# A change to a kernel

A Trainium2 kernel in raw Bass. Each change is traced through the code before it is run; then its result is given, and at the end why.

## The inputs

From the reference program:

~~~python
kernel_name = 'mk_decoder_postln_d1_seqx_r8_d112e0'
~~~

The reference program's inputs, by name, type and shape:

~~~text
x: float32 [4, 256, 128]
ctx_1024: float32 [4, 256, 128]
mask_BxSxS2_if1: int32 [4, 256, 256]
L0_attn_Wq: float32 [128, 128]
L0_attn_Wk: float32 [128, 128]
L0_attn_Wv: float32 [128, 128]
L0_attn_Wo: float32 [128, 128]
L0_attn_b_o: float32 [128]
L0_attn_rel_k_emb: float32 [65, 8]
L0_attn_rel_v_emb: float32 [65, 8]
L0_xattn_Wq: float32 [128, 128]
L0_xattn_bq: float32 [128]
L0_xattn_Wk: float32 [128, 128]
L0_xattn_bk: float32 [128]
L0_xattn_Wv: float32 [128, 128]
L0_xattn_bv: float32 [128]
L0_xattn_Wo: float32 [128, 128]
L0_xattn_bo: float32 [128]
L0_ffn_w1_w: float32 [512, 128]
L0_ffn_w1_s: float32 [512]
L0_ffn_w2_w: float32 [512, 128]
L0_ffn_w2_s: float32 [512]
L0_ffn_h1_w: float32 [512, 512]
L0_ffn_h1_s: float32 [512]
L0_ffn_h2_w: float32 [512, 512]
L0_ffn_h2_s: float32 [512]
L0_ffn_w3_w: float32 [128, 512]
L0_ffn_w3_s: float32 [128]
~~~

## The kernel

This version passes the check below.

~~~python
from contextlib import ExitStack
import concourse.bass as bass
from concourse import mybir
F32 = mybir.dt.float32
BF16 = mybir.dt.bfloat16
I32 = mybir.dt.int32
ALU = mybir.AluOpType
ACT = mybir.ActivationFunctionType
AX = mybir.AxisListType
P = 128
B, S, D = 4, 256, 128
H, DK = 16, 8
G, K4 = 4, 4
PAIRS = H // 2
STACK = [(0, 0), (0, 1), (0, 2), (1, 0), (1, 1), (2, 0)]
SHIFT = len(STACK) * DK
WIDE = 128
TOK = B * S
NT = TOK // P
HID = 512
NO = HID // P
MAX_REL = 32
NREL = 2 * MAX_REL + 1
BLK = 64
WIN = [0, 32, 96, 128]
VWIN = WIN + [(w + P) % S for w in WIN]
EPS = 1e-5
NEG = -1.0e9
HALO = 384
BH = B * H
VC = DK + 1
HI, MID, LO = range(P, P + 3)
def build(nc, x, xT, ctxT, mask, consts, ones, wqT, wkT, wvT, woT, b_o, relk, relv, relv_far,
          xwq, xbq, xwk, xbk, xwv, xbv, xwo, xbo,
          w1, s1, w2, s2, h1, hs, h2, w3, s3, out):
    with ExitStack() as ctx:
        def sb(name, shape, dt=F32, stack=ctx):
            return stack.enter_context(nc.sbuf_tensor(name, shape, dt))
        def sem(name):
            return ctx.enter_context(nc.semaphore(name))
        ps = ctx.enter_context(nc.psum_tensor("ps", [P, 8, 512], F32))
        con = sb("con", [P, P + 8])
        ident = con[:, 0:P]
        x_nat = sb("x_nat", [P, NT, D])
        ctx_sb = sb("ctx_sb", [P, TOK])
        wo_sb = sb("wo_sb", [P, D])
        xw_sb = sb("xw_sb", [P, 4, D])
        rows = sb("rows", [P, 4, D])
        cols = sb("cols", [P, 2 + 4 * NO])
        near = sb("near", [P, S, BH])
        rv = sb("rv", [P, P * DK + WIDE - 2 * DK])
        pvs = sb("pvs", [P, 2, BH, VC])
        half_pow = sb("half_pow", [P, NT])
        mv = sb("mv", [P, 3, NT, 2])
        rstd = sb("rstd", [P, 3, NT])
        stats = sb("stats", [P, NT, 6])
        early = ExitStack()
        xT_sb = sb("xT_sb", [P, B, HALO], stack=early)
        wv_sb = sb("wv_sb", [P, D], stack=early)
        table = sb("table", [P, 2 * P], BF16, stack=early)
        rvfar = sb("rvfar", [P, 4, DK], stack=early)
        q_st = sb("q_st", [P, PAIRS, 2, B, S], BF16, stack=early)
        k_st = sb("k_st", [P, PAIRS, B, 2 * S], BF16, stack=early)
        V_RUN = 2 * B * 2 * H * 2 * VC
        vw = sb("vw", [P, V_RUN + WIDE - 2 * VC], stack=early)
        vw_at = vw[:, 0:V_RUN].rearrange("p (b s f h e d) -> p b s f h e d", b=B, s=2, f=2, h=H, e=2)
        mq = sb("mq", [P, 2, B, H], stack=early)
        mr = sb("mr", [P, 2, B, H], stack=early)
        negm = sb("negm", [P, 2, B, H], stack=early)
        negm_left = sb("negm_left", [P, 2, B, H], stack=early)
        negm_bf = sb("negm_bf", [P, 2, 2, B, H], BF16, stack=early)
        negm_st = sb("negm_st", [P, 2, B, 3 * H], stack=early)
        mt = sb("mt", [3 * H, B, S], BF16, stack=early)
        with ExitStack() as projecting:
            wq_sb = sb("wq_sb", [P, D], stack=projecting)
            wk_sb = sb("wk_sb", [P, D], stack=projecting)
            relraw = sb("relraw", [P, 2 * P], stack=projecting)
            cut_bf = sb("cut_bf", [P, 2, 2 * P], BF16, stack=projecting)
            q_part = sb("q_part", [P, 2, 3, 512], BF16, stack=projecting)
            k_part = sb("k_part", [P, 2, 3, 2, 2, S], BF16, stack=projecting)
        far = sb("far", [P, 2, 512], stack=early)
        early.close()
        mask_sb = sb("mask_sb", [P, NT, S], I32)
        w1_sb = sb("w1_sb", [P, HID])
        w2_sb = sb("w2_sb", [P, HID])
        h1_sb = sb("h1_sb", [P, NO, HID])
        h2_sb = sb("h2_sb", [P, NO, HID])
        w3_sb = sb("w3_sb", [P, NO, D])
        rvo = sb("rvo", [BH, S, DK])
        lsum = sb("lsum", [P, 2, BH])
        num = sb("num", [P, 2, BH, DK])
        catt = sb("catt", [P, 2, BH, DK])
        cattT = sb("cattT", [P, TOK])
        y = sb("y", [P, NT, D])
        xb = sb("xb", [P, NT, D])
        xn = sb("xn", [P, 3, NT, D])
        xnT = sb("xnT", [P, 2, TOK])
        qT = sb("qT", [P, TOK])
        kT = sb("kT", [P, TOK])
        v_nat = sb("v_nat", [P, NT, D])
        keep = sb("keep", [P, NT, S])
        pen = sb("pen", [P, NT, S])
        sc = sb("sc", [P, NT, S])
        smax = sb("smax", [P, NT])
        ssum = sb("ssum", [P, NT])
        srec = sb("srec", [P, NT])
        silu = sb("silu", [P, 2, 512])
        flat = near[:, :, :].rearrange("p i m -> p (i m)")
        full, left = (flat[:, n * 3072:(n + 1) * 3072].rearrange("p (f w t) -> p f w t", f=2, w=3) for n in range(2))
        cut = flat[:, 2 * 3072:2 * 3072 + 5 * 2 * P].rearrange("p (n u) -> p n u", n=5)
        hid = flat[:, 0:3 * NO * TOK].rearrange("p (l o t) -> p l o t", l=3, o=NO)
        rest = 3 * NO * TOK
        pT = flat[:, rest:rest + 2 * TOK].rearrange("p (t j i) -> p t j i", t=NT, j=2)
        cT = flat[:, rest + 2 * TOK:rest + 3 * TOK]
        q_way = nc.dram_tensor("q_way", [len(STACK), D, TOK], BF16, kind="Internal").ap()
        k_way = nc.dram_tensor("k_way", [len(STACK), D, 2 * TOK], BF16, kind="Internal").ap()
        m_way = nc.dram_tensor("m_way", [B, 3, 2, PAIRS, S], BF16, kind="Internal").ap()
        ld_first, ld_mid, ld_late = sem("ld_first"), sem("ld_mid"), sem("ld_late")
        ld_weights = sem("ld_weights")
        proj_ready, full_done, parts_done = sem("proj_ready"), sem("full_done"), sem("parts_done")
        ones_placed, zeros_set = sem("ones_placed"), sem("zeros_set")
        parts_out = [sem(f"parts_out{n}") for n in range(2)]
        stacked = [sem(f"stacked{n}") for n in range(2)]
        dve_step = sem("dve_step")
        ones_set, v_ready = sem("ones_set"), sem("v_ready")
        v_copied = [sem("v_copied_win"), sem("v_copied_far")]
        table_done = sem("table_done")
        rel_ready, rel_copied = sem("rel_ready"), sem("rel_copied")
        nat_ready, nat_read = sem("nat_ready"), sem("nat_read")
        dist_ready, dist_read = sem("dist_ready"), sem("dist_read")
        negm_done, negm_turned, negm_copied = sem("negm_done"), sem("negm_turned"), sem("negm_copied")
        shift_out = [sem(f"shift_out{b}") for b in range(B)]
        shift_placed = [sem(f"shift_placed{b}") for b in range(B)]
        near_ready, far_ready, near_added = sem("near_ready"), sem("far_ready"), sem("near_added")
        exp_near, exp_far = sem("exp_near"), sem("exp_far")
        pv_done, pv_ready, pv_copied = sem("pv_done"), sem("pv_ready"), sem("pv_copied")
        relv_ready, relv_even, relv_odd = sem("relv_ready"), sem("relv_even"), sem("relv_odd")
        relv_turned, catt_done = sem("relv_turned"), sem("catt_done")
        cattT_ready, cattT_copied = sem("cattT_ready"), sem("cattT_copied")
        kT_ready, kT_copied = sem("kT_ready"), sem("kT_copied")
        xv_ready, xv_copied = sem("xv_ready"), sem("xv_copied")
        att_ready, ln_var, ln_rstd = sem("att_ready"), sem("ln_var"), sem("ln_rstd")
        y_done, pool_step = sem("y_done"), sem("pool_step")
        xn_done, xnT_ready, xnT_copied = sem("xn_done"), sem("xnT_ready"), sem("xnT_copied")
        qT_ready, qT_copied = sem("qT_ready"), sem("qT_copied")
        xs_ready, xs_max, xs_exp, xs_norm = sem("xs_ready"), sem("xs_max"), sem("xs_exp"), sem("xs_norm")
        xs_masked = sem("xs_masked")
        pT_ready, pT_copied = sem("pT_ready"), sem("pT_copied")
        cT_ready, cT_copied = sem("cT_ready"), sem("cT_copied")
        gate_ready, silu_done, gate_done = sem("gate_ready"), sem("silu_done"), sem("gate_done")
        mid1_ready, mid1_done = sem("mid1_ready"), sem("mid1_done")
        mid2_ready, mid2_done = sem("mid2_ready"), sem("mid2_done")
        ffn_ready, stored = sem("ffn_ready"), sem("stored")
        N_FIRST, N_MID, N_LATE, N_WEIGHTS = 5, 5, 14, 6
        Q_WAYS = 6
        def heads_of(near, b, half, g):
            return near[:, half * P:(half + 1) * P, :].rearrange("p i (h b) -> p b h i", b=B)[
                :, b, K4 * g:K4 * g + K4, :]
        def units():
            for q in range(B * 2 * G):
                yield q, q // 8, q // G % 2, q % G
        block = ctx.enter_context(nc.Block())
        @block.sync
        def _(sp):
            for dst, src in ((xT_sb, xT), (wq_sb, wqT), (wk_sb, wkT), (con, consts), (relraw, relk)):
                sp.dma_start(dst[:], src).then_inc(ld_first, 16)
            for side in range(2):
                r = side * BLK + SHIFT
                sp.dma_start(k_st[r:(side + 1) * BLK].rearrange("p a b j -> p (a b j)"),
                             ones.partition_broadcast(BLK - SHIFT)).then_inc(ones_placed, 16)
            for dst, src in ((wv_sb[:], wvT), (wo_sb[:], woT),
                             (x_nat[:], x.rearrange("(t p) d -> p t d", p=P)), (rvfar[:], relv_far)):
                sp.dma_start(dst, src).then_inc(ld_mid, 16)
            slide = bass.AP(relv.tensor, 0, [[DK, P], [1, P * DK + WIDE - 2 * DK]])
            sp.dma_start(rv[:], slide).then_inc(ld_mid, 16)
            for half in range(2):
                sp.wait_ge(parts_done, 3 * (half + 1))
                for p, (qp, kp) in enumerate(STACK):
                    sp.dma_start(q_way[p, :, half * 512:(half + 1) * 512],
                                 q_part[:, half, qp, :]).then_inc(parts_out[half], 16)
                    sp.dma_start(k_way[p, :, half * 1024:(half + 1) * 1024],
                                 k_part[:, half, kp].rearrange("p b s j -> p (b s j)")).then_inc(parts_out[half], 16)
                if half == 0:
                    sp.wait_ge(zeros_set, 1)
                sp.wait_ge(parts_out[half], 16 * 2 * Q_WAYS)
                for e in range(2):
                    for p in range(len(STACK)):
                        r = slice(e * BLK + p * DK, e * BLK + (p + 1) * DK)
                        sp.dma_start(q_st[r, :, e, 2 * half:2 * half + 2, :].rearrange("p a b i -> p a (b i)"),
                                     q_way[p].rearrange("(a e d) t -> e d a t", e=2, d=DK)
                                     [e, :, :, half * 512:(half + 1) * 512]).then_inc(stacked[half], 16)
                        sp.dma_start(k_st[r, :, 2 * half:2 * half + 2, :].rearrange("p a b i -> p a (b i)"),
                                     k_way[p].rearrange("(a e d) t -> e d a t", e=2, d=DK)
                                     [e, :, :, half * 1024:(half + 1) * 1024]).then_inc(stacked[half], 16)
            late = ((ctx_sb[:], ctxT), (xw_sb[:, 0, :], xwq), (xw_sb[:, 1, :], xwk), (xw_sb[:, 2, :], xwv),
                    (xw_sb[:, 3, :], xwo),
                    (rows[:, 0, :], b_o.partition_broadcast(P)), (rows[:, 1, :], xbv.partition_broadcast(P)),
                    (rows[:, 2, :], xbo.partition_broadcast(P)), (rows[:, 3, :], s3.partition_broadcast(P)),
                    (cols[:, 0:1], xbq), (cols[:, 1:2], xbk),
                    (cols[:, 2:2 + NO], s1), (cols[:, 2 + NO:2 + 2 * NO], s2),
                    (cols[:, 2 + 2 * NO:2 + 4 * NO], hs))
            for dst, src in late:
                sp.dma_start(dst, src).then_inc(ld_late, 16)
            for b in range(B):
                sp.wait_ge(negm_copied, b + 1)
                sp.dma_start(m_way[b].rearrange("m e a i -> (m e a) i"), mt[:, b, :]).then_inc(shift_out[b], 16)
                sp.wait_ge(shift_out[b], 16)
                for e in range(2):
                    r = e * BLK + SHIFT
                    sp.dma_start(q_st[r:r + 3, :, e, b, :], m_way[b, :, e]).then_inc(shift_placed[b], 16)
            sp.wait_ge(pv_done, 4 * 8)
            for dst, src in ((mask_sb[:], mask.rearrange("(t p) j -> p t j", p=P)), (w1_sb[:], w1), (w2_sb[:], w2),
                             (h1_sb[:], h1.rearrange("(k p) o -> p k o", p=P)),
                             (h2_sb[:], h2.rearrange("(k p) o -> p k o", p=P)),
                             (w3_sb[:], w3.rearrange("(k p) o -> p k o", p=P))):
                sp.dma_start(dst, src).then_inc(ld_weights, 16)
            sp.wait_ge(xn_done, 3 * NT)
            sp.dma_start(out.rearrange("(t p) d -> p t d", p=P), xn[:, 2]).then_inc(stored, 16)
            sp.wait_ge(stored, 16)
        @block.tensor
        def _(pe):
            mm, turn = nc.tensor.matmul, nc.tensor.transpose
            pe.wait_ge(ld_first, 16 * N_FIRST)
            for n in range(4):
                mm(ps[:, n, :], (wq_sb, wk_sb)[n % 2][:], xT_sb[:, n // 2 * 2:n // 2 * 2 + 2, 0:S],
                   start=True, stop=True).then_inc(proj_ready, 1)
            pe.wait_ge(ld_mid, 16 * N_MID)
            for n in range(2 * B):
                b, side = n // 2, n % 2
                if n >= 2:
                    pe.wait_ge(v_copied[side], n // 2)
                for w in range(4):
                    j0 = VWIN[4 * side + w]
                    last = mm(ps[:, 4 + n % 2, w * D:(w + 1) * D], xT_sb[:, b, j0:j0 + P], wv_sb[:],
                              start=True, stop=True)
                last.then_inc(v_ready, 1)
            def relative(n):
                if n >= 2:
                    pe.wait_ge(rel_copied, n - 1)
                for e in range(8):
                    i = 8 * n + e
                    o = i - WIN[i // BLK]
                    last = mm(ps[:, 6 + n % 2, e * BH:(e + 1) * BH], table[:, P - 1 - o:2 * P - 1 - o],
                              q_st[:, :, :, :, i].rearrange("p a e b -> p (a e b)"), start=True, stop=True)
                last.then_inc(rel_ready, 1)
            def natural(b, half, g):
                u = (2 * b + half) * G + g
                for pair in range(2):
                    n = 2 * u + pair
                    if n >= 2:
                        pe.wait_ge(nat_read, n - 1)
                    for e in range(2):
                        last = mm(ps[:, n % 2, e * S:(e + 1) * S],
                                  q_st[:, 2 * g + pair, e, b, half * P:(half + 1) * P],
                                  k_st[:, 2 * g + pair, b, S:2 * S], start=True, stop=True)
                    last.then_inc(nat_ready, 1)
                if u >= 1:
                    pe.wait_ge(dist_read, u)
                if half == 0 and g == 0 and b >= 1:
                    pe.wait_ge(negm_copied, b)
                for k in range(K4):
                    last = mm(ps[:, 2, k * 66:k * 66 + 66],
                              q_st[:, 2 * g + k // 2, k % 2, b, half * P:(half + 1) * P],
                              table[:, P - 1 - MAX_REL:P - 1 - MAX_REL + 66], start=True, stop=True)
                last.then_inc(dist_ready, 1)
            def turn_maxima(b):
                pe.wait_ge(negm_done, b + 1)
                for half in range(2):
                    last = turn(ps[0:3 * H, 2, half * P:(half + 1) * P], negm_st[:, half, b, :], ident)
                last.then_inc(negm_turned, 1)
            def scores(q, b, half, g):
                if q == 0:
                    pe.wait_ge(v_copied[0], B)
                    pe.wait_ge(v_copied[1], B)
                if q % 8 == 0:
                    pe.wait_ge(shift_placed[b], 16 * 2)
                if q >= 2:
                    pe.wait_ge(near_added, q - 1)
                    pe.wait_ge(exp_far, q - 1)
                for what, bank, done in ((0, 3 + q % 2, near_ready), (1, 5 + q % 2, far_ready)):
                    if q < 2 and what == 1:
                        pe.wait_ge(rel_copied, S // 8)
                    for pair in range(2):
                        for e in range(2):
                            blk = 2 * half + e
                            j0 = (S + WIN[blk], WIN[blk] + P)[what]
                            o = ps[:, bank, pair * S:(pair + 1) * S].rearrange(
                                "p (k f i) -> p k f i", k=2, f=2)[:, :, e, :]
                            last = mm(o, k_st[:, 2 * g + pair, b, j0:j0 + P],
                                      q_st[:, 2 * g + pair, :, b, blk * BLK:(blk + 1) * BLK],
                                      start=True, stop=True)
                    last.then_inc(done, 1)
            def vw_run(b, side, half, h):
                at = (((b * 2 + side) * 2 + half) * H + h) * 2 * VC
                return vw[:, at:at + WIDE]
            def values(q, b, half, g):
                pe.wait_ge(exp_near, q + 1)
                pe.wait_ge(exp_far, q + 1)
                if g == 0:
                    if q == 0:
                        pe.wait_ge(rel_copied, S // 8)
                    else:
                        pe.wait_ge(pv_copied, q // G)
                for k in range(K4):
                    h = K4 * g + k
                    o = ps[:, 7, h * 2 * VC:h * 2 * VC + WIDE]
                    mm(o, near[:, half * P:(half + 1) * P, h * B + b], vw_run(b, 0, half, h),
                       start=True, stop=False)
                    last = mm(o, far[:, q % 2, k * P:(k + 1) * P], vw_run(b, 1, half, h),
                              start=False, stop=True)
                last.then_inc(pv_done, 1)
            pe.wait_ge(full_done, 6)
            pe.wait_ge(stacked[0], 16 * 4 * len(STACK))
            pe.wait_ge(ones_placed, 16 * 2)
            pe.wait_ge(table_done, 1)
            for u in range(2 * G):
                natural(0, u // G, u % G)
            turn_maxima(0)
            pe.wait_ge(stacked[1], 16 * 4 * len(STACK))
            for n in range(S // 8):
                relative(n)
            before = None
            for q, b, half, g in units():
                scores(q, b, half, g)
                if b + 1 < B:
                    natural(b + 1, half, g)
                if before:
                    values(*before)
                before = (q, b, half, g)
                if q % 8 == 7 and b + 1 < B:
                    turn_maxima(b + 1)
            values(*before)
            for n in range(S // 2):
                job, o = n // 16, 2 * n - WIN[2 * n // BLK]
                if n % 16 == 0 and job >= 4:
                    pe.wait_ge(relv_even, job - 3)
                    pe.wait_ge(relv_odd, job - 3)
                c0, r0 = n % 16 * 2 * DK, (P - 2 - o) * DK
                last = mm(ps[:, job % 4, c0:c0 + WIDE], near[:, 2 * n:2 * n + 2, :].rearrange("p i m -> p (i m)"),
                          rv[:, r0:r0 + WIDE], start=True, stop=True)
                if n % 16 == 15:
                    last.then_inc(relv_ready, 1)
            pe.wait_ge(ld_late, 16 * N_LATE)
            pe.wait_ge(exp_far, 4 * 8)
            pe.wait_ge(pv_copied, 2 * B)
            for n in range(2):
                mm(ps[:, 6 + n, :], xw_sb[:, 1, :], ctx_sb[:, n * 512:(n + 1) * 512],
                   start=True, stop=True).then_inc(kT_ready, 1)
            pe.wait_ge(near_added, 4 * 8)
            pe.wait_ge(relv_even, 8)
            pe.wait_ge(relv_odd, 8)
            for half in range(2):
                for d in range(DK):
                    last = turn(ps[:, 4 + half, d * BH:(d + 1) * BH], rvo[:, half * P:(half + 1) * P, d],
                                con[0:BH, 0:BH])
                last.then_inc(relv_turned, 1)
            for n in range(2):
                for e in range(4):
                    t = 4 * n + e
                    last = mm(ps[:, 2 + n, e * D:(e + 1) * D], ctx_sb[:, t * P:(t + 1) * P], xw_sb[:, 2, :],
                              start=True, stop=True)
                last.then_inc(xv_ready, 1)
            pe.wait_ge(catt_done, 2)
            for n in range(2):
                for e in range(4):
                    t = 4 * n + e
                    last = turn(ps[:, n, e * P:(e + 1) * P],
                                catt[:, t % 2, t // 2 * H:(t // 2 + 1) * H, :].rearrange("p h d -> p (h d)"), ident)
                last.then_inc(cattT_ready, 1)
            for n in range(2):
                pe.wait_ge(cattT_copied, n + 1)
                for e in range(4):
                    t = 4 * n + e
                    last = mm(ps[:, 4 + n, e * D:(e + 1) * D], cattT[:, t * P:(t + 1) * P], wo_sb[:],
                              start=True, stop=True)
                last.then_inc(att_ready, 1)
            def turn_x(layer):
                if layer == 0:
                    pe.wait_ge(kT_copied, 2)
                for n in range(2):
                    pe.wait_ge(xn_done, NT * layer + 4 * n + 4)
                    for e in range(4):
                        t = 4 * n + e
                        last = turn(ps[:, 6 + n, e * P:(e + 1) * P], xn[:, layer, t, :], ident)
                    last.then_inc(xnT_ready, 1)
            turn_x(0)
            for n in range(2):
                pe.wait_ge(xnT_copied, n + 1)
                mm(ps[:, n, :], xw_sb[:, 0, :], xnT[:, 0, n * 512:(n + 1) * 512],
                   start=True, stop=True).then_inc(qT_ready, 1)
            pe.wait_ge(xv_copied, 2)
            for n in range(4):
                pe.wait_ge(qT_copied, n // 2 + 1)
                for e in range(2):
                    t = 2 * n + e
                    last = mm(ps[:, 2 + n, e * S:(e + 1) * S], qT[:, t * P:(t + 1) * P],
                              kT[:, n * S:(n + 1) * S], start=True, stop=True)
                last.then_inc(xs_ready, 1)
            for n in range(4):
                pe.wait_ge(xs_norm, 2 * n + 2)
                for e in range(4):
                    last = turn(ps[:, (6 + n) % 8, e * P:(e + 1) * P],
                                sc[:, 2 * n + e // 2, e % 2 * P:(e % 2 + 1) * P], ident)
                last.then_inc(pT_ready, 1)
            for b in range(B):
                pe.wait_ge(pT_copied, b + 1)
                for jh in range(2):
                    last = mm(ps[:, 2 + b // 2, b % 2 * S:(b % 2 + 1) * S], v_nat[:, 2 * b + jh, :],
                              pT[:, 2 * b:2 * b + 2, jh, :], start=(jh == 0), stop=(jh == 1))
                if b % 2:
                    last.then_inc(cT_ready, 1)
            for n in range(2):
                pe.wait_ge(cT_copied, n + 1)
                for e in range(4):
                    t = 4 * n + e
                    last = mm(ps[:, 4 + n, e * D:(e + 1) * D], cT[:, t * P:(t + 1) * P], xw_sb[:, 3, :],
                              start=True, stop=True)
                last.then_inc(att_ready, 1)
            turn_x(1)
            pe.wait_ge(ld_weights, 16 * N_WEIGHTS)
            for n in range(2 * NO):
                th, o = n // NO, n % NO
                if o == 0:
                    pe.wait_ge(xnT_copied, 3 + th)
                if n >= 2:
                    pe.wait_ge(gate_done, n - 1)
                bank = n % 2 * 2
                mm(ps[:, bank, :], w1_sb[:, o * P:(o + 1) * P], xnT[:, 1, th * 512:(th + 1) * 512],
                   start=True, stop=True)
                mm(ps[:, bank + 1, :], w2_sb[:, o * P:(o + 1) * P], xnT[:, 1, th * 512:(th + 1) * 512],
                   start=True, stop=True).then_inc(gate_ready, 1)
            for w, bank0, src, ready, given, free in (
                    (h1_sb, 4, 0, mid1_ready, gate_done, mid1_done), (h2_sb, 0, 1, mid2_ready, mid1_done, mid2_done)):
                for n in range(2 * NO):
                    th, o = n // NO, n % NO
                    pe.wait_ge(given, NO * (th + 1))
                    if src == 1 and n == 0:
                        pe.wait_ge(gate_done, 2 * NO)
                    if n >= 4:
                        pe.wait_ge(free, n - 3)
                    for k in range(NO):
                        last = mm(ps[:, bank0 + n % 4, :], w[:, k, o * P:(o + 1) * P],
                                  hid[:, src, k, th * 512:(th + 1) * 512], start=(k == 0), stop=(k == NO - 1))
                    last.then_inc(ready, 1)
            pe.wait_ge(mid1_done, 2 * NO)
            for n in range(2):
                pe.wait_ge(mid2_done, NO * (n + 1))
                for e in range(4):
                    t = 4 * n + e
                    for k in range(NO):
                        last = mm(ps[:, 4 + n, e * D:(e + 1) * D], hid[:, 2, k, t * P:(t + 1) * P],
                                  w3_sb[:, k, :], start=(k == 0), stop=(k == NO - 1))
                last.then_inc(ffn_ready, 1)
        @block.scalar
        def _(act):
            run = nc.scalar.activation
            act.wait_ge(ld_first, 16 * N_FIRST)
            first, final = relraw[:, 0:1], relraw[:, 2 * P - 2:2 * P - 1]
            for half in range(2):
                act.wait_ge(proj_ready, 2 * half + 1)
                run(full[:, half, 0, :], ps[:, 2 * half, :], ACT.Copy).then_inc(full_done, 1)
                act.wait_ge(proj_ready, 2 * half + 2)
                for side, bias in ((0, final), (1, first)):
                    run(full[:, half, 1 + side, :], ps[:, 2 * half + 1, :], ACT.Identity,
                        bias=bias).then_inc(full_done, 1)
            act.wait_ge(ones_set, 1)
            for b in range(B):
                act.wait_ge(v_ready, 2 * b + 1)
                for half in range(2):
                    last = run(vw_at[:, b, 0, half, :, :, 0:DK].rearrange("p h e d -> p e h d"),
                               ps[:, 4, half * S:(half + 1) * S].rearrange("p (e h d) -> p e h d", e=2, h=H), ACT.Copy)
                last.then_inc(v_copied[0], 1)
            for n in range(S // 8):
                act.wait_ge(rel_ready, n + 1)
                run(near[:, 8 * n:8 * n + 8, :].rearrange("p i m -> p (i m)"), ps[:, 6 + n % 2, :],
                    ACT.Copy).then_inc(rel_copied, 1)
            def copy_maxima(b):
                act.wait_ge(negm_turned, b + 1)
                run(mt[:, b, :], ps[0:3 * H, 2, 0:S], ACT.Copy).then_inc(negm_copied, 1)
            copy_maxima(0)
            for q, b, half, g in units():
                act.wait_ge(far_ready, q + 1)
                if q >= 2:
                    act.wait_ge(pv_done, q - 1)
                run(far[:, q % 2, :], ps[:, 5 + q % 2, :], ACT.Exp, scale=float(DK) ** -0.5).then_inc(exp_far, 1)
                act.wait_ge(near_added, q + 1)
                tile = heads_of(near, b, half, g)
                run(tile, tile, ACT.Exp, scale=float(DK) ** -0.5).then_inc(exp_near, 1)
                if q % 8 == 7 and b + 1 < B:
                    copy_maxima(b + 1)
            for n in range(8):
                act.wait_ge(relv_ready, n + 1)
                run(rvo[:, 32 * n + 1:32 * (n + 1):2, :],
                    ps[BH:P, n % 4, 0:32 * DK].rearrange("p (i e d) -> p i e d", e=2, d=DK)[:, :, 0, :],
                    ACT.Copy).then_inc(relv_odd, 1)
            for n in range(2):
                act.wait_ge(kT_ready, n + 1)
                run(kT[:, n * 512:(n + 1) * 512], ps[:, 6 + n, :], ACT.Identity, bias=cols[:, 1:2]).then_inc(kT_copied, 1)
            for n in range(2):
                act.wait_ge(cattT_ready, n + 1)
                run(cattT[:, n * 512:(n + 1) * 512], ps[:, n, :], ACT.Copy).then_inc(cattT_copied, 1)
            for n in range(2):
                act.wait_ge(xnT_ready, n + 1)
                run(xnT[:, 0, n * 512:(n + 1) * 512], ps[:, 6 + n, :], ACT.Copy).then_inc(xnT_copied, 1)
            for n in range(2):
                act.wait_ge(qT_ready, n + 1)
                run(qT[:, n * 512:(n + 1) * 512], ps[:, n, :], ACT.Identity, bias=cols[:, 0:1]).then_inc(qT_copied, 1)
            for t in range(NT):
                act.wait_ge(xs_max, t // 2 + 1)
                run(sc[:, t, :], sc[:, t, :], ACT.Exp, bias=smax[:, t:t + 1],
                    accum_out=ssum[:, t:t + 1]).then_inc(xs_exp, 1)
            for n in range(4):
                act.wait_ge(pT_ready, n + 1)
                run(pT[:, 2 * n:2 * n + 2, :, :].rearrange("p t j i -> p (t j i)"), ps[:, (6 + n) % 8, :],
                    ACT.Copy).then_inc(pT_copied, 1)
            for n in range(2):
                act.wait_ge(cT_ready, n + 1)
                run(cT[:, n * 512:(n + 1) * 512], ps[:, 2 + n, :], ACT.Copy).then_inc(cT_copied, 1)
            for n in range(2):
                act.wait_ge(xnT_ready, 3 + n)
                run(xnT[:, 1, n * 512:(n + 1) * 512], ps[:, 6 + n, :], ACT.Copy).then_inc(xnT_copied, 1)
            for n in range(2 * NO):
                act.wait_ge(gate_ready, n + 1)
                if n >= 2:
                    act.wait_ge(gate_done, n - 1)
                run(silu[:, n % 2, :], ps[:, n % 2 * 2, :], ACT.Silu,
                    scale=cols[:, 2 + n % NO:3 + n % NO]).then_inc(silu_done, 1)
            for bank0, dst, ready, done in ((4, 1, mid1_ready, mid1_done), (0, 2, mid2_ready, mid2_done)):
                for n in range(2 * NO):
                    th, o = n // NO, n % NO
                    act.wait_ge(ready, n + 1)
                    c0 = 2 + (1 + dst) * NO + o
                    run(hid[:, dst, o, th * 512:(th + 1) * 512], ps[:, bank0 + n % 4, :], ACT.Gelu,
                        scale=cols[:, c0:c0 + 1]).then_inc(done, 1)
        @block.gpsimd
        def _(pool):
            nc.gpsimd.memset(vw[:], 1.0).then_inc(ones_set, 1)
            nc.gpsimd.memset(half_pow[:], -0.5).then_inc(pool_step, 1)
            pool.wait_ge(pool_step, 1)
            for layer in range(3):
                for n in range(2):
                    pool.wait_ge(ln_var, 2 * layer + n + 1)
                    r = rstd[:, layer, 4 * n:4 * n + 4]
                    nc.gpsimd.tensor_scalar(r, mv[:, layer, 4 * n:4 * n + 4, 1], EPS, None, ALU.add
                                            ).then_inc(pool_step, 1)
                    pool.wait_ge(pool_step, 2 + 2 * layer + n)
                    nc.gpsimd.tensor_tensor(r, r, half_pow[:, 4 * n:4 * n + 4], ALU.pow).then_inc(ln_rstd, 1)
        @block.vector
        def _(dve):
            v = nc.vector
            steps = [0]
            def settle(ins):
                steps[0] += 1
                ins.then_inc(dve_step, 1)
                dve.wait_ge(dve_step, steps[0])
            def col(c):
                return con[:, c:c + 1]
            v.memset(q_st[:].rearrange("p a e b i -> p (a e b i)").bitcast(F32), 0.0).then_inc(zeros_set, 1)
            def cut_parts(whole, rest, parts):
                settle(v.tensor_copy(parts[0], whole))
                settle(v.tensor_tensor(rest, whole, parts[0], ALU.subtract))
                settle(v.tensor_copy(parts[1], rest))
                return v.tensor_tensor(parts[2], rest, parts[1], ALU.subtract)
            for half in range(2):
                for what in range(3):
                    dve.wait_ge(full_done, 3 * half + what + 1)
                    if what == 0:
                        whole, rest = full[:, half, 0, :], left[:, half, 0, :]
                        parts = [q_part[:, half, m, :] for m in range(3)]
                    else:
                        whole, rest = (t[:, half, what, :].rearrange("p (b j) -> p b j", b=2) for t in (full, left))
                        parts = [k_part[:, half, m, :, what - 1, :] for m in range(3)]
                    cut_parts(whole, rest, parts).then_inc(parts_done, 1)
            dve.wait_ge(ld_first, 16 * N_FIRST)
            settle(v.tensor_scalar(cut[:, 0, :], relraw[:], relraw[:, 0:1], None, ALU.subtract))
            settle(cut_parts(cut[:, 0, :], cut[:, 1, :], [cut_bf[:, 0, :], cut_bf[:, 1, :], cut[:, 2, :]]))
            settle(v.tensor_scalar(cut[:, 3, :], cut_bf[:, 0, :], col(HI), None, ALU.mult))
            settle(v.scalar_tensor_tensor(cut[:, 4, :], cut_bf[:, 1, :], col(MID), cut[:, 3, :], ALU.mult, ALU.add))
            v.scalar_tensor_tensor(table[:], cut[:, 2, :], col(LO), cut[:, 4, :],
                                   ALU.mult, ALU.add).then_inc(table_done, 1)
            dve.wait_ge(ones_set, 1)
            dve.wait_ge(ld_mid, 16 * N_MID)
            for b in range(B):
                dve.wait_ge(v_ready, 2 * b + 2)
                for half in range(2):
                    last = v.tensor_tensor(
                        vw_at[:, b, 1, half, :, :, 0:DK].rearrange("p h e d -> p e h d"),
                        ps[:, 5, half * S:(half + 1) * S].rearrange("p (e h d) -> p e h d", e=2, h=H),
                        rvfar[:, 2 * half:2 * half + 2, :].unsqueeze(2).to_broadcast([P, 2, H, DK]), ALU.add)
                last.then_inc(v_copied[1], 1)
            def maxima(b, half, g):
                u = (2 * b + half) * G + g
                for pair in range(2):
                    n, h = 2 * u + pair, K4 * g + 2 * pair
                    dve.wait_ge(nat_ready, n + 1)
                    v.tensor_reduce(mq[:, half, b, h:h + 2], ps[:, n % 2, :].rearrange("p (h j) -> p h j", h=2),
                                    AX.X, ALU.max).then_inc(nat_read, 1)
                dve.wait_ge(dist_ready, u + 1)
                v.tensor_reduce(mr[:, half, b, K4 * g:K4 * g + K4],
                                ps[:, 2, 0:K4 * 66].rearrange("p (h r) -> p h r", h=K4),
                                AX.X, ALU.max).then_inc(dist_read, 1)
            def shift(b):
                dve.wait_ge(dist_read, 8 * (b + 1))
                settle(v.scalar_tensor_tensor(negm[:, :, b, :], mq[:, :, b, :], -1.0, mr[:, :, b, :],
                                              ALU.mult, ALU.subtract))
                st = [negm_st[:, :, b, m * H:(m + 1) * H].rearrange("p f (e a) -> p f a e", e=2) for m in range(3)]
                def by_pair(t):
                    return t.rearrange("p f (a e) -> p f a e", e=2)
                whole, rest = negm[:, :, b, :], negm_left[:, :, b, :]
                bf = [negm_bf[:, m, :, b, :] for m in range(2)]
                settle(cut_parts(whole, rest, [bf[0], bf[1], negm[:, :, b, :]]))
                v.tensor_copy(st[0], by_pair(bf[0]))
                v.tensor_copy(st[1], by_pair(bf[1]))
                settle(v.tensor_copy(st[2], by_pair(negm[:, :, b, :])))
                dve.nop().then_inc(negm_done, 1)
            def add_relative(q, b, half, g):
                dve.wait_ge(near_ready, q + 1)
                if q == 0:
                    dve.wait_ge(rel_copied, S // 8)
                tile = heads_of(near, b, half, g)
                v.tensor_tensor(tile, ps[:, 3 + q % 2, :].rearrange("p (k i) -> p k i", k=K4), tile,
                                ALU.add).then_inc(near_added, 1)
            def copy_values(q, b, half):
                dve.wait_ge(pv_done, q + 1)
                for e in range(2):
                    r = slice(e * BLK, (e + 1) * BLK)
                    last = v.tensor_copy(pvs[r, half, b * H:(b + 1) * H, :],
                                         ps[r, 7, 0:2 * VC * H].rearrange("p (h e d) -> p h e d", e=2, d=VC)[:, :, e, :])
                last.then_inc(pv_copied, 1)
            for half in range(2):
                for g in range(G):
                    maxima(0, half, g)
            shift(0)
            for q, b, half, g in units():
                if q % G == 0 and q:
                    pass
                add_relative(q, b, half, g)
                if b + 1 < B:
                    maxima(b + 1, half, g)
                if q % G == 1 and q > G:
                    copy_values(q - 2, (q - 2) // 8, (q - 2) // G % 2)
                if q % 8 == 7 and b + 1 < B:
                    shift(b + 1)
            copy_values(4 * 8 - 1, B - 1, 1)
            for n in range(8):
                dve.wait_ge(relv_ready, n + 1)
                v.tensor_copy(rvo[:, 32 * n:32 * (n + 1):2, :],
                              ps[0:BH, n % 4, 0:32 * DK].rearrange("p (i e d) -> p i e d", e=2, d=DK)[:, :, 1, :]
                              ).then_inc(relv_even, 1)
            dve.wait_ge(pv_copied, 2 * B)
            settle(v.reciprocal(lsum[:], pvs[:, :, :, DK]))
            for half in range(2):
                dve.wait_ge(relv_turned, half + 1)
                for b in range(B):
                    turned = ps[:, 4 + half, :].rearrange("p (d h b) -> p b h d", d=DK, b=B)[:, b]
                    last = v.tensor_tensor(num[:, half, b * H:(b + 1) * H, :], turned,
                                           pvs[:, half, b * H:(b + 1) * H, 0:DK], ALU.add)
                settle(last)
                v.tensor_tensor(catt[:, half], num[:, half], lsum[:, half, :].unsqueeze(2).to_broadcast([P, BH, DK]),
                                ALU.mult).then_inc(catt_done, 1)
            dve.wait_ge(ld_late, 16 * N_LATE)
            dve.wait_ge(ld_weights, 16 * N_WEIGHTS)
            v.tensor_scalar(keep[:], mask_sb[:], 0.0, None, ALU.not_equal)
            v.tensor_scalar(pen[:], mask_sb[:], 0.0, NEG, ALU.is_equal, ALU.mult)
            for n in range(2):
                dve.wait_ge(xv_ready, n + 1)
                v.tensor_tensor(v_nat[:, 4 * n:4 * n + 4, :], ps[:, 2 + n, :].rearrange("p (t d) -> p t d", t=4),
                                rows[:, 1:2, :].to_broadcast([P, 4, D]), ALU.add).then_inc(xv_copied, 1)
            def residual(base, bias_row):
                settle(v.tensor_tensor(xb[:], base, rows[:, bias_row:bias_row + 1, :].to_broadcast([P, NT, D]),
                                       ALU.add))
            def norm(layer, ready, count, scale=None):
                for n in range(2):
                    dve.wait_ge(ready, count + n + 1)
                    t0 = slice(4 * n, 4 * n + 4)
                    src = ps[:, 4 + n, :].rearrange("p (t d) -> p t d", t=4)
                    if scale is not None:
                        settle(v.tensor_tensor(y[:, t0, :], src, scale, ALU.mult))
                        src = y[:, t0, :]
                    settle(v.tensor_tensor(y[:, t0, :], src, (xb if layer < 2 else xn[:, 1])[:, t0, :], ALU.add))
                    for t in range(4 * n, 4 * n + 4):
                        last = v.bn_stats(stats[:, t, :], y[:, t, :])
                    settle(last)
                    for t in range(4 * n, 4 * n + 4):
                        last = v.bn_aggr(mv[:, layer, t, :], stats[:, t, :])
                    last.then_inc(ln_var, 1)
                    dve.wait_ge(ln_rstd, 2 * layer + n + 1)
                    for t in range(4 * n, 4 * n + 4):
                        v.tensor_scalar(xn[:, layer, t, :], y[:, t, :], mv[:, layer, t, 0:1],
                                        rstd[:, layer, t:t + 1], ALU.subtract, ALU.mult).then_inc(xn_done, 1)
            residual(x_nat[:], 0)
            norm(0, att_ready, 0)
            dve.wait_ge(xn_done, NT)
            residual(xn[:, 0], 2)
            for n in range(4):
                dve.wait_ge(xs_ready, n + 1)
                two = slice(2 * n, 2 * n + 2)
                settle(v.scalar_tensor_tensor(sc[:, two, :], ps[:, 2 + n, :].rearrange("p (t j) -> p t j", t=2),
                                              float(D) ** -0.5, keep[:, two, :], ALU.mult, ALU.mult))
                settle(v.tensor_tensor(sc[:, two, :], sc[:, two, :], pen[:, two, :], ALU.add))
                v.tensor_reduce(smax[:, two], sc[:, two, :], AX.X, ALU.max, negate=True).then_inc(xs_max, 1)
            for t in range(NT):
                dve.wait_ge(xs_exp, t + 1)
                settle(v.reciprocal(srec[:, t:t + 1], ssum[:, t:t + 1]))
                v.tensor_scalar(sc[:, t, :], sc[:, t, :], srec[:, t:t + 1], None, ALU.mult).then_inc(xs_norm, 1)
            norm(1, att_ready, 2)
            for n in range(2 * NO):
                th, o = n // NO, n % NO
                dve.wait_ge(silu_done, n + 1)
                v.scalar_tensor_tensor(hid[:, 0, o, th * 512:(th + 1) * 512], ps[:, n % 2 * 2 + 1, :],
                                       cols[:, 2 + NO + o:3 + NO + o], silu[:, n % 2, :],
                                       ALU.mult, ALU.mult).then_inc(gate_done, 1)
            norm(2, ffn_ready, 0, rows[:, 3:4, :].to_broadcast([P, 4, D]))
def kernel(**inputs):
    import ml_dtypes
    import numpy as np
    import concourse.bacc as bacc
    from concourse.bass_utils import run_bass_kernel_spmd
    a = {k.replace("L0_", ""): np.asarray(v) for k, v in inputs.items()}
    tokens = a["x"].reshape(TOK, D)
    around = [j % S for j in range(HALO)]
    clipped = [min(max(u - (P - 1), -MAX_REL), MAX_REL) + MAX_REL for u in range(2 * P + WIDE // DK)]
    far_rows = [[(0 if (w + P) + c >= S else NREL - 1) for w in WIN] for c in range(P)]
    consts = np.zeros((P, P + 8), np.float32)
    consts[:, :P] = np.eye(P, dtype=np.float32)
    for r in range(P):
        if r % BLK < SHIFT:
            consts[r, HI + STACK[r % BLK // DK][1]] = 1
    def columns(s):
        return s.reshape(-1, P).T
    arrays = dict(
        x=tokens, xT=a["x"].transpose(2, 0, 1)[:, :, around],
        ctxT=a["ctx_1024"].reshape(TOK, D).T, mask=a["mask_BxSxS2_if1"].reshape(TOK, S),
        consts=consts, ones=np.ones(PAIRS * B * 2 * S, ml_dtypes.bfloat16),
        wqT=a["attn_Wq"].T, wkT=a["attn_Wk"].T, wvT=a["attn_Wv"].T, woT=a["attn_Wo"].T, b_o=a["attn_b_o"],
        relk=np.tile(a["attn_rel_k_emb"][clipped[:2 * P]].T, (H, 1)),
        relv=a["attn_rel_v_emb"][clipped], relv_far=a["attn_rel_v_emb"][far_rows],
        xwq=a["xattn_Wq"].T, xbq=a["xattn_bq"].reshape(D, 1), xwk=a["xattn_Wk"].T, xbk=a["xattn_bk"].reshape(D, 1),
        xwv=a["xattn_Wv"].T, xbv=a["xattn_bv"], xwo=a["xattn_Wo"].T, xbo=a["xattn_bo"],
        w1=a["ffn_w1_w"].T, s1=columns(a["ffn_w1_s"]), w2=a["ffn_w2_w"].T, s2=columns(a["ffn_w2_s"]),
        h1=a["ffn_h1_w"].T, hs=np.concatenate([columns(a["ffn_h1_s"]), columns(a["ffn_h2_s"])], 1),
        h2=a["ffn_h2_w"].T, w3=a["ffn_w3_w"].T, s3=a["ffn_w3_s"])
    arrays = {k: np.ascontiguousarray(v) for k, v in arrays.items()}
    nc = bacc.Bacc("TRN2", target_bir_lowering=False, num_devices=1)
    ap = {k: nc.dram_tensor("in_" + k, v.shape, mybir.dt.from_np(v.dtype), kind="ExternalInput").ap()
          for k, v in arrays.items()}
    result = nc.dram_tensor("out", (TOK, D), F32, kind="ExternalOutput").ap()
    build(nc, *(ap.get(n) for n in (
        "x", "xT", "ctxT", "mask", "consts", "ones", "wqT", "wkT", "wvT", "woT", "b_o", "relk", "relv", "relv_far",
        "xwq", "xbq", "xwk", "xbk", "xwv", "xbv", "xwo", "xbo",
        "w1", "s1", "w2", "s2", "h1", "hs", "h2", "w3", "s3")), result)
    r = run_bass_kernel_spmd(nc, [{"in_" + k: v for k, v in arrays.items()}], core_ids=[0])
    return r.results[0]["out"].reshape(B, S, D)
~~~

## The check

Each version is built for the chip and then run in the instruction-level simulator with its race detector on. The run must end, and the outputs must be finite and agree with the reference within bounds. A version can fail by a data race, a semaphore race, a deadlock, NaN or inf, wrong values, a read of memory that it has not written, or a refusal by the build. The simulator fills memory that was never written with NaN and refuses most reads of bytes that still belong to an earlier tile.

## Change 1, to the kernel above

~~~diff
--- before.py
+++ after.py
@@ -205,6 +205,8 @@
                 sp.wait_ge(negm_copied, b + 1)
                 sp.dma_start(m_way[b].rearrange("m e a i -> (m e a) i"), mt[:, b, :]).then_inc(shift_out[b], 16)
                 sp.wait_ge(shift_out[b], 16)
+                if b == 0:
+                    sp.wait_ge(rel_ready, S // 8)
                 for e in range(2):
                     r = e * BLK + SHIFT
                     sp.dma_start(q_st[r:r + 3, :, e, b, :], m_way[b, :, e]).then_inc(shift_placed[b], 16)
@@ -316,19 +318,26 @@
             for u in range(2 * G):
                 natural(0, u // G, u % G)
             turn_maxima(0)
+            for u in range(2):
+                natural(1, 0, u)
             pe.wait_ge(stacked[1], 16 * 4 * len(STACK))
             for n in range(S // 8):
                 relative(n)
+                if n % 8 == 7 and n < 24:
+                    u = 2 + n // 8
+                    natural(1, u // G, u % G)
+            for u in range(5, 2 * G):
+                natural(1, u // G, u % G)
             before = None
             for q, b, half, g in units():
                 scores(q, b, half, g)
-                if b + 1 < B:
-                    natural(b + 1, half, g)
+                if q % 8 == 0 and b + 1 < B:
+                    turn_maxima(b + 1)
+                if b + 2 < B:
+                    natural(b + 2, half, g)
                 if before:
                     values(*before)
                 before = (q, b, half, g)
-                if q % 8 == 7 and b + 1 < B:
-                    turn_maxima(b + 1)
             values(*before)
             for n in range(S // 2):
                 job, o = n // 16, 2 * n - WIN[2 * n // BLK]
@@ -470,24 +479,24 @@
                     last = run(vw_at[:, b, 0, half, :, :, 0:DK].rearrange("p h e d -> p e h d"),
                                ps[:, 4, half * S:(half + 1) * S].rearrange("p (e h d) -> p e h d", e=2, h=H), ACT.Copy)
                 last.then_inc(v_copied[0], 1)
+            def copy_maxima(b):
+                act.wait_ge(negm_turned, b + 1)
+                run(mt[:, b, :], ps[0:3 * H, 2, 0:S], ACT.Copy).then_inc(negm_copied, 1)
+            copy_maxima(0)
             for n in range(S // 8):
                 act.wait_ge(rel_ready, n + 1)
                 run(near[:, 8 * n:8 * n + 8, :].rearrange("p i m -> p (i m)"), ps[:, 6 + n % 2, :],
                     ACT.Copy).then_inc(rel_copied, 1)
-            def copy_maxima(b):
-                act.wait_ge(negm_turned, b + 1)
-                run(mt[:, b, :], ps[0:3 * H, 2, 0:S], ACT.Copy).then_inc(negm_copied, 1)
-            copy_maxima(0)
             for q, b, half, g in units():
                 act.wait_ge(far_ready, q + 1)
                 if q >= 2:
                     act.wait_ge(pv_done, q - 1)
                 run(far[:, q % 2, :], ps[:, 5 + q % 2, :], ACT.Exp, scale=float(DK) ** -0.5).then_inc(exp_far, 1)
+                if q % 8 == 0 and b + 1 < B:
+                    copy_maxima(b + 1)
                 act.wait_ge(near_added, q + 1)
                 tile = heads_of(near, b, half, g)
                 run(tile, tile, ACT.Exp, scale=float(DK) ** -0.5).then_inc(exp_near, 1)
-                if q % 8 == 7 and b + 1 < B:
-                    copy_maxima(b + 1)
             for n in range(8):
                 act.wait_ge(relv_ready, n + 1)
                 run(rvo[:, 32 * n + 1:32 * (n + 1):2, :],
@@ -627,20 +636,19 @@
                     last = v.tensor_copy(pvs[r, half, b * H:(b + 1) * H, :],
                                          ps[r, 7, 0:2 * VC * H].rearrange("p (h e d) -> p h e d", e=2, d=VC)[:, :, e, :])
                 last.then_inc(pv_copied, 1)
-            for half in range(2):
-                for g in range(G):
-                    maxima(0, half, g)
-            shift(0)
+            for b in range(2):
+                for half in range(2):
+                    for g in range(G):
+                        maxima(b, half, g)
+                shift(b)
             for q, b, half, g in units():
-                if q % G == 0 and q:
-                    pass
                 add_relative(q, b, half, g)
-                if b + 1 < B:
-                    maxima(b + 1, half, g)
+                if b + 2 < B:
+                    maxima(b + 2, half, g)
                 if q % G == 1 and q > G:
                     copy_values(q - 2, (q - 2) // 8, (q - 2) // G % 2)
-                if q % 8 == 7 and b + 1 < B:
-                    shift(b + 1)
+                if q % 8 == 7 and b + 2 < B:
+                    shift(b + 2)
             copy_values(4 * 8 - 1, B - 1, 1)
             for n in range(8):
                 dve.wait_ge(relv_ready, n + 1)
~~~

### Trace

**Step 1. Hunks.**
- SP: at `b == 0`, a new `sp.wait_ge(rel_ready, S // 8)` sits between the store to `m_way` and the write of the shift rows of `q_st`.
- PE, before the units: `natural(1, ...)` now runs around `relative`, using banks 0, 1, 2, `nat_ready`, `nat_read`, `dist_ready`, `dist_read`, `negm_copied`.
- PE, in the units: `turn_maxima(b + 1)` moves from `q % 8 == 7` to `q % 8 == 0`, after `scores`; `natural(b + 2)` replaces `natural(b + 1)`.
- ACT: `copy_maxima(0)` moves ahead of the 32 relative copies; `copy_maxima(b + 1)` moves to `q % 8 == 0`, between the far and near exponentials.
- DVE: maxima and shift for batches 0 and 1 come first; the loop then serves `b + 2`. A `pass` is dropped.

**Step 2. Is the order of `natural` calls still the order of its counters?** In `natural`, u = (2b+half)·4+g. Batch 0 gives u = 0..7. The new prefix calls local u 0 and 1, giving 8 and 9. Inside the relative loop, n = 7, 15, 23 give `u = 2 + n // 8` = 2, 3, 4, so 10, 11, 12; n = 31 is cut by `n < 24`. Then `range(5, 8)` gives 13, 14, 15. Units q = 0..7 call batch 2 (16..23), q = 8..15 batch 3 (24..31), and nothing after that. DVE runs maxima for u = 0..7, shift 0, 8..15, shift 1, then 16..31 with the same q. Both sequences match, and the counts end at 64 for nat and 32 for dist.

**Step 3. Are the operands of the early `natural(1, 0, 0)` written?** It runs before `pe.wait_ge(stacked[1], ...)`. It reads `q_st[..., 1, ...]` and `k_st[..., 1, S:2S]`. The half 0 loads fill `2 * half:2 * half + 2`, batches 0 and 1, and PE has already waited `stacked[0]` for 96 (4·6·16 = 384 in semaphore units). The zeros come ahead of those loads through `zeros_set`, and the ones rows through `ones_placed`. Batches 2 and 3, still landing, are other bytes. Batch 2 is first read by `relative(0)`, after the `stacked[1]` wait.

**Step 4. Bank 2 around batch 0 and 1.** `turn_maxima(0)` waits `negm_done` 1, and `shift(0)` waited `dist_read` 8, so the DVE reads are over. `natural(1,0,0)` then waits `nat_read` 15, writes bank 0, waits 16, writes bank 1, and before touching bank 2 waits `dist_read` 8 and `negm_copied` 1. That last increment is ACT's `copy_maxima(0)`, the reader of the turned tile. Had it stayed behind the relative copies this would be a cycle: PE would not reach `relative`. Its new place is after the `v_copied[0]` copies only, whose `v_ready` PE gave earlier, so no cycle forms.

**Step 5. The relative loop.** `relative` uses banks 6 and 7, `natural` 0 to 2. At n = 7 PE waits `nat_read` for u = 10: n = 20 needs 19. DVE is inside `maxima(1, ...)` and depends only on `nat_ready` and `dist_ready`, both already issued for the earlier u. `relative(8)` needs `rel_copied` 7, from ACT, which waits on `rel_ready` alone. After n = 31, u = 13..15 need only DVE. `shift(1)` then raises `negm_done` to 2 without any unit running.

**Step 6. Does the shift-row DMA of batch 0 meet `relative`?** `relative` reads `q_st[:, :, :, :, i]`, every partition and batch, rows 48 to 50 included. Formerly `negm_copied` 1 came after all the copies. It now comes before them, so the old edge is gone. The new wait for `rel_ready` 32 replaces it: that increment rides on the last matmul of `relative(31)`, and the Trainium skill's tensor engine page says matmuls finish in program order. `rel_ready` reaches exactly 32 and has one producer. SP's later batches follow this wait in its own stream, so they are covered too.

**Step 7. Can that SP wait hang?** Both `stacked` halves and the late loads are issued before it. The 32 increments need `negm_copied` 1, DVE and ACT, none of which waits for `shift_placed` or `ld_late` at that point. `scores(0)` waits `shift_placed[0]` 32 after all relatives are issued. It closes.

**Step 8. The DMA against `natural`.** The batch 0 DMA may overlap u = 13..15, which read batch 1 only. The batch 1 DMA starts at `negm_copied` 2, during units 0..7, while PE reads batch 0 in `scores` and batch 2 in `natural`. For batch b itself, `negm_copied` b+1 follows `negm_done` b+1, which follows every `nat_ready` and `dist_ready` of that batch. So no natural product of b sees its own shift, and the maxima keep their values. Would interleaved strides count as overlap? The byte sets are disjoint, and the passing order already had half 1 loads beside `natural(0)` in the same tensor.

**Step 9. Unit 0.** PE: `scores(0)` into banks 3 and 5, `turn_maxima(1)` with `negm_done` 2 met (and `dist_read` 16 inside `shift(1)`), then `natural(2,0,0)` waits `negm_copied` 2 before bank 2. ACT: `far_ready` 1, exp far, `copy_maxima(1)` waits `negm_turned` 2, given already by PE. DVE: `add_relative(0)` with `near_ready` 1. `values(0)` comes in iteration 1 with `exp_near` 1. Nothing is circular.

**Step 10. Unit 8, the middle.** `scores(8)` needs `shift_placed[1]`, `near_added` 7 and `exp_far` 7. `turn_maxima(2)` needs `negm_done` 3, from DVE at q = 7: `add_relative(7)`, maxima u = 23, `shift(2)`. Does DVE need `values(7)`, which PE issues later in this same iteration? Its last `copy_values` was at q = 5, for `pv_done` 4, issued in iteration 4. No. ACT at q = 8 needs `pv_done` 7, from iteration 7, and `exp_near` 8 rests on `near_added` 8. Then `negm_copied` 3 frees `natural(3,0,0)`.

**Step 11. Last trips.** q = 15: `shift(3)`. q = 16: `turn_maxima(3)` and `copy_maxima(3)`, `negm_copied` 4; SP places batch 3 before `scores(24)`. At q = 24, `b + 1 < B` is false on both engines. Turns, copies and `negm_done` all end at 4.

**Step 12. Later reuse.** Relv jobs write banks 0 to 3 after `values(31)`, which waited `exp_near` 32. ACT issued `copy_maxima(3)` far earlier in its FIFO, and the banks 0 and 1 reads precede `negm_done` 4. The maxima buffers and `mt` are indexed by b, so running ahead overwrites nothing. Weight loads over the early tiles still wait `pv_done` 32, which follows every `shift_placed`. The first write to `far` remains after `stacked[1]`, through PE and ACT.

**Step 13. Weighing.** No cycle, changed value or unordered pair appeared. The riskiest new access is the batch 0 write into `q_st` rows 48 to 50, closed by `sp.wait_ge(rel_ready, S // 8)`; next is bank 2 at unit 0, closed by `pe.wait_ge(negm_copied, b)`. The forecast is a pass.

Verdict before the run: it passes the check (chance of passing: 93 in 100).

### Result

The version passed the check.

## Why change 1 passed

A near version failed with a data race:

~~~text
RaceCondition: Single-core race (core 0)
WRITE(q_st) without proper synchronization with prior op READ(q_st) which is PE instruction #119, but this WRITE is only synchronized with PE instructions through #102. The current op is SDMA packets on HWDGE queue of SP (qSPDynamicHW) engines 0,1,2 (#99 on engine 0).
Prior Instruction I-347 :  PE Matmult wait:S[stacked1]>=384 out=[dt.float32@ps_set+3072:[[4096, 128], [1, 64]]] in=[dt.bfloat16@q_st_set:[[16384, 128], [256, 64]], dt.bfloat16@table_set+127:[[256, 128], [1, 128]]] start_tensor_calc=True stop_tensor_calc=True tile_size=(128, 128) tile_position=(0, 0) 
[cut]
~~~

From that version to this one:

~~~diff
--- before.py
+++ after.py
@@ -206,4 +206,6 @@
                 sp.dma_start(m_way[b].rearrange("m e a i -> (m e a) i"), mt[:, b, :]).then_inc(shift_out[b], 16)
                 sp.wait_ge(shift_out[b], 16)
+                if b == 0:
+                    sp.wait_ge(rel_ready, S // 8)
                 for e in range(2):
                     r = e * BLK + SHIFT
@@ -322,7 +324,9 @@
             for n in range(S // 8):
                 relative(n)
-                if n % 4 == 3 and n // 4 < 6:
-                    u = 2 + n // 4
+                if n % 8 == 7 and n < 24:
+                    u = 2 + n // 8
                     natural(1, u // G, u % G)
+            for u in range(5, 2 * G):
+                natural(1, u // G, u % G)
             before = None
             for q, b, half, g in units():
~~~

In the change, `copy_maxima(0)` runs before ACT's 32 relative copies. `negm_copied` 1 therefore no longer implies that `relative` has finished, as it did when the copies came first. It starts SP's batch 0 turn, whose DMA writes rows `q_st[r:r + 3, :, e, b, :]`. Meanwhile `relative(n)` reads `q_st[:, :, :, :, i]` on all partitions and batches. The edge is restored by `if b == 0:` / `sp.wait_ge(rel_ready, S // 8)`. `rel_ready` 32 is raised by the last matmul of `relative(31)`, and the Trainium skill's tensor engine page states that matmuls complete in program order.

The near version lacks that wait. Its message names a WRITE of `q_st` on SP's queue, synchronized with PE only through #102, against a READ by PE #119. I-347 waits `stacked1` >= 384, writes `ps_set+3072` (bank 6, 6·512) and reads `table_set+127` (`P - 1 - o` with o = 0). That is the first matmul of `relative(0)`. The other hunk only spaces the `natural(1, ...)` calls differently and orders no DMA. The rule, that a DMA write must wait on a semaphore covering another engine's earlier reads, is seen in the message and in the code's own edges.

On a chip. No chip run of this version is shown, and a pass in the simulator leaves that open.

The trace in hindsight. The forecast was right. Step 6 decided it: it found the lost edge and the new wait that replaces it, which the near version's race confirms. Step 3 is false in "`stacked[0]` for 96": the wait is `16 * 4 * len(STACK)` = 384, from 24 DMAs of 16 each; the 384 in its parenthesis is right, and the conclusion stands. The other counts recompute: `nat_read` 15, 16 and 19, `dist_read` 8 and 16, `pv_done` 4 and 7, totals 64 and 32. The pass settles the simulator's view of the hang doubts in steps 4, 7, 9 and 10 and of the stride overlap in step 8. No step rested on left-out lines.

To carry over. When a semaphore's increment is moved ahead of other work on its engine, list every waiter that relied on that work being over, and check that each DMA behind such a waiter still has a wait covering the last reader of the bytes it overwrites.
